# A change to a kernel

A Trainium2 kernel in Tile for eight cores. Each change is traced through the code before it is run; then its result is given, and at the end why.

## The inputs

From the reference program:

~~~python
kernel_name = 'mk_prb_d1_jaxref_r4_f7141c'
~~~

The reference program's inputs, by name, type and shape, before any split over the cores:

~~~text
L0_attn_input_tensor: bfloat16 [8, 512, 256]
L0_attn_ln_gamma: bfloat16 [256]
L0_attn_ln_beta: bfloat16 [256]
L0_attn_W_in: bfloat16 [256, 1160]
L0_attn_b_in: bfloat16 [1160]
L0_attn_A_log: bfloat16 [8]
L0_attn_D_skip: bfloat16 [8]
L0_attn_dt_bias: bfloat16 [8]
L0_attn_W_out: bfloat16 [512, 256]
L0_attn_b_out: bfloat16 [256]
L0_ffn_Wq: bfloat16 [256, 256]
L0_ffn_bq: bfloat16 [256]
L0_ffn_Wk: bfloat16 [256, 256]
L0_ffn_bk: bfloat16 [256]
L0_ffn_Wv: bfloat16 [256, 256]
L0_ffn_bv: bfloat16 [256]
L0_ffn_Wo: bfloat16 [256, 256]
L0_ffn_bo: bfloat16 [256]
L0_ffn_router_w: bfloat16 [256, 1]
L0_ffn_router_b: bfloat16 [1]
L0_ffn_W1: bfloat16 [4, 256, 1024]
L0_ffn_b1: bfloat16 [4, 1024]
L0_ffn_W2: bfloat16 [4, 1024, 256]
L0_ffn_b2: bfloat16 [4, 256]
L0_ffn_ln1_g: bfloat16 [256]
L0_ffn_ln1_b: bfloat16 [256]
L0_ffn_ln2_g: bfloat16 [256]
L0_ffn_ln2_b: bfloat16 [256]
~~~

## The kernel

This version passes the check below. Parts that the changes do not touch are left out, as marked.

~~~python
from concourse import bass, mybir
from concourse.bass import MemoryType
from concourse.libnrt import PhysicalAddress, physical_to_logical_core_id
from concourse.replica_groups import get_dma_mask_from_physical
BF = mybir.dt.bfloat16
F32 = mybir.dt.float32
F16 = mybir.dt.float16
I32 = mybir.dt.int32
ACT = mybir.ActivationFunctionType
OP = mybir.AluOpType
AX = mybir.AxisListType
EPS = 1e-5
def input_shard_spec():
    return {"L0_attn_input_tensor": (("core_a", "core_b", "hbm"), None, None)}
def bc(ap, dim, n):
    s = list(ap.shape)
    return ap.unsqueeze(dim).broadcast_to(s[:dim] + [n] + s[dim:])
def to_rank0(arm):
    rank = arm.logical % 8
    chip = arm.pa.phys - arm.pa.phys % 8
    (dst,) = [c for c in range(chip, chip + 8) if physical_to_logical_core_id(c, arm.node_id_4) == arm.logical - rank]
    pa = PhysicalAddress.from_phys(dst, node_id=arm.node_id_4)
    return rank, pa, (0xFFFF if rank == 0 else get_dma_mask_from_physical(arm.pa.phys, dst))
def kernel(tc, ins, outs):
    nc = tc.nc
    V, S, T, G = nc.vector, nc.scalar, nc.tensor, nc.gpsimd
    A = {k[8:]: v for k, v in ins.items() if k.startswith("L0_attn_")}
    F = {k[7:]: v for k, v in ins.items() if k.startswith("L0_ffn_")}
# ... lines 29 to 32 left out
    with es:
        cst = es.enter_context(tc.tile_pool(name="cst", bufs=1))
        sm = es.enter_context(tc.tile_pool(name="sm", bufs=2))
        hp = es.enter_context(tc.tile_pool(name="hp", bufs=2))
        es_m = contextlib.ExitStack()
        es_a = contextlib.ExitStack()
        pha = es_a.enter_context(tc.tile_pool(name="pha", bufs=1))
        wk = es_a.enter_context(tc.tile_pool(name="wk", bufs=2))
        def ct(shape, dt, name):
            return cst.tile(shape, dt, name=name, tag=name)
        def at(shape, dt, name):
            return pha.tile(shape, dt, name=name, tag=name)
        one_bf = ct([128, 128], BF, "one_bf")
        V.memset(one_bf[:], 1.0)
        ident = ct([128, 128], BF, "ident")
        G.affine_select(out=ident[:], in_=one_bf[:], pattern=[[-1, 128]], compare_op=OP.is_equal, fill=0.0, base=0, channel_multiplier=1)
        hm = ct([128, 8], F32, "hm")
        V.memset(hm[:], 1.0)
        G.affine_select(out=hm[:], in_=hm[:], pattern=[[-16, 8]], compare_op=OP.is_ge, fill=0.0, base=0, channel_multiplier=1)
        G.affine_select(out=hm[:], in_=hm[:], pattern=[[16, 8]], compare_op=OP.is_ge, fill=0.0, base=15, channel_multiplier=-1)
        hmx = ct([128, 2], F32, "hmx")
        V.tensor_reduce(out=hmx[:], in_=hm[:].rearrange("p (i j) -> p j i", j=2), axis=AX.X, op=OP.add)
        nhalf = ct([128, 8], F32, "nhalf")
        V.memset(nhalf[:], -0.5)
        x_sb = ct([128, 4, 256], BF, "x_sb")
        def load_w(name, src, eng, kd, n):
            t = (at if name in ("win", "wq", "wkk", "wv", "wout") else ct)([128, kd, n], BF, name)
            eng.dma_start(out=t[:], in_=src.rearrange("(k p) n -> p k n", p=128))
            return t
        vr = ct([16, 128], BF, "vr")
        def row(r, src, n):
            nc.sync.dma_start(out=vr[r:r + n, :], in_=src.rearrange("(r c) -> r c", c=128))
        def bcast(name, src, n):
            t = ct([128, n], BF, name)
            nc.sync.dma_start(out=t[:], in_=bc(src, 0, 128))
            return t
        for tb in range(4):
            (nc.sync if tb % 2 == 0 else nc.scalar).dma_start(out=x_sb[:, tb, :], in_=x_in[0, tb * 128:(tb + 1) * 128, :])
        wq = load_w("wq", F["Wq"][:, :], nc.scalar, 2, 256)
        wkk = load_w("wkk", F["Wk"][:, :], nc.scalar, 2, 256)
        row(0, A["ln_gamma"][:], 2)
        row(2, A["ln_beta"][:], 2)
        row(6, F["bq"][:], 2)
        row(8, F["bk"][:], 2)
        row(10, F["bv"][:], 2)
        row(4, A["b_in"][1024:1152], 1)
        nc.sync.dma_start(out=vr[5:6, 0:64], in_=A["b_in"][1088:1152].unsqueeze(0))
        nc.sync.dma_start(out=vr[5:6, 64:128], in_=A["b_in"][1024:1088].unsqueeze(0))
        win = at([128, 2, 1160], BF, "win")
        nc.sync.dma_start(out=win[:, :, 1024:1160], in_=A["W_in"][:, 1024:1160].rearrange("(k p) n -> p k n", p=128))
        dtb_b = bcast("dtb_b", A["dt_bias"][:], 8)
        binc_b = bcast("binc_b", A["b_in"][1024:1160], 136)
        alog_b = bcast("alog_b", A["A_log"][:], 8)
        vr2 = ct([32, 128], BF, "vr2")
        wv = load_w("wv", F["Wv"][:, :], nc.sync, 2, 256)
        nc.sync.dma_start(out=win[:, :, 512:1024], in_=A["W_in"][:, 512:1024].rearrange("(k p) n -> p k n", p=128))
        dsk_b = bcast("dsk_b", A["D_skip"][:], 8)
        bin_b = bcast("bin_b", A["b_in"][512:1024], 512)
        brow = ct([128, 1024], BF, "brow")
        G.memset(brow[:], 0.0)
        nc.sync.dma_start(out=brow[0:1, 0:512], in_=A["b_in"][0:512].unsqueeze(0))
# ... lines 94 to 98 left out
        nc.sync.dma_start(out=brow[1:2, 768:1024], in_=F["ln2_b"][:].unsqueeze(0))
        g1_b = bcast("g1_b", F["ln1_g"][:], 256)
        b1l_b = bcast("b1l_b", F["ln1_b"][:], 256)
        g2_b = bcast("g2_b", F["ln2_g"][:], 256)
        rw_b = bcast("rw_b", F["router_w"].rearrange("a b -> (a b)"), 256)
        nc.sync.dma_start(out=vr2[:], in_=F["b1"].rearrange("e (r c) -> (e r) c", c=128))
# ... lines 105 to 117 left out
        G.affine_select(out=row0[:], in_=one_bf[:], pattern=[[0, 128]], compare_op=OP.is_ge, fill=0.0, base=0, channel_multiplier=-1)
        row1 = ct([128, 128], BF, "row1")
        G.affine_select(out=row1[:], in_=one_bf[:], pattern=[[0, 128]], compare_op=OP.is_ge, fill=0.0, base=1, channel_multiplier=-1)
        tri_bf = ct([128, 128], BF, "tri_bf")
        G.affine_select(out=tri_bf[:], in_=one_bf[:], pattern=[[1, 128]], compare_op=OP.is_ge, fill=0.0, base=0, channel_multiplier=-1)
        tri_h = ct([128, 128], F16, "tri_h")
        G.affine_select(out=tri_h[:], in_=one_h[:], pattern=[[1, 128]], compare_op=OP.is_ge, fill=0.0, base=0, channel_multiplier=-1)
        u_h = ct([128, 128], F16, "u_h")
        G.affine_select(out=u_h[:], in_=one_h[:], pattern=[[-1, 128]], compare_op=OP.is_gt, fill=0.0, base=0, channel_multiplier=1)
        def ln_stats(src, name, n):
            st = ct([128, n, 6], F32, name + "st")
            mv = ct([128, n, 2], F32, name + "mv")
            for i in range(n):
                V.bn_stats(out=st[:, i, :], in_=src(i))
            for i in range(n):
                V.bn_aggr(out=mv[:, i, :], in_=st[:, i, :])
            return mv
        psA = es_a.enter_context(tc.tile_pool(name="psA", bufs=4, space=MemoryType.PSUM))
        psS = es_a.enter_context(tc.tile_pool(name="psS", bufs=2, space=MemoryType.PSUM))
        def pA(dt=F32, n=512):
            return psA.tile([128, n], dt, name="pA", tag="pA")
        def warm(n):
            wm = pA()
            for i in range(n):
                T.matmul(wm[:, 0:128], lhsT=one_bf[:], rhs=one_bf[:], start=True, stop=True)
# ... lines 143 to 146 left out
        V.tensor_scalar(out=ve[:, 0:4], in0=mv[:, :, 1], scalar1=EPS, scalar2=None, op0=OP.add)
        V.scalar_tensor_tensor(out=ve[:, 4:8], in0=ve[:, 0:4], scalar=EPS, in1=mv[:, :, 1], op0=OP.mult, op1=OP.add)
        S.activation(out=ve[:], in_=ve[:], func=ACT.Ln)
        S.activation(out=rs[:], in_=ve[:], func=ACT.Exp, scale=-0.5)
# ... lines 151 to 157 left out
        def do_nmb(i):
            V.tensor_scalar(out=nmb[:, i, :], in0=x_sb[:, i, :], scalar1=mv[:, i, 0:1], scalar2=rs[:, 4 + i:5 + i], op0=OP.subtract, op1=OP.mult)
# ... lines 160 to 162 left out
        for kd in range(2):
            pt = pA(BF, 1024)
            for tb in range(4):
                T.transpose(pt[:, tb * 128:(tb + 1) * 128], xnb[:, tb, kd * 128:(kd + 1) * 128], ident[:])
            if kd == 0:
                S.copy(out=xT[:, kd, :], in_=pt[:, 0:512])
            else:
                V.tensor_copy(out=xT[:, kd, :], in_=pt[:, 0:512])
        for i in range(1, 4):
            do_nmb(i)
        vc = ct([128, 16], F32, "vc")
        pt = pA(BF, 1024)
        T.transpose(pt[:, 0:12], vr[0:12, :], ident[0:12, 0:12])
        V.tensor_copy(out=vc[:, 0:12], in_=pt[:, 0:12])
        b1c = ct([128, 32], F32, "b1c")
        def do_b1c():
            pt = pA(BF, 1024)
            T.transpose(pt[:, 0:32], vr2[:], ident[0:32, 0:32])
            V.tensor_copy(out=b1c[:], in_=pt[:, 0:32])
        bq4 = ct([128, 2], F32, "bq4")
        V.tensor_scalar(out=bq4[:], in0=vc[:, 6:8], scalar1=0.25, scalar2=None, op0=OP.mult)
        qT = at([128, 2, 512], BF, "qT")
        kz = at([128, 2, 2, 512], BF, "kz")
        bkm = ct([128, 2, 2], F32, "bkm")
        for j in range(2):
            V.tensor_scalar(out=bkm[:, j, :], in0=vc[:, 8:10], scalar1=hmx[:, j:j + 1], scalar2=None, op0=OP.mult)
        vaug = at([128, 4, 16, 17], BF, "vaug")
        G.memset(vaug[:, :, :, 16:17], 1.0)
        def proj_fm(w, m):
            p = pA()
            for kd in range(2):
                T.matmul(p[:], lhsT=w[:, kd, m * 128:(m + 1) * 128], rhs=xT[:, kd, :], start=(kd == 0), stop=(kd == 1))
            return p
        def do_q(m):
            p = proj_fm(wq, m)
            def post():
                S.activation(out=qT[:, m, :], in_=p[:], func=ACT.Identity, bias=bq4[:, m:m + 1], scale=0.25)
            act_q.append(post)
        def do_k(m):
            p = proj_fm(wkk, m)
            def mask(j):
                V.tensor_scalar(out=kz[:, j, m, :], in0=p[:], scalar1=hmx[:, j:j + 1], scalar2=bkm[:, j, m:m + 1], op0=OP.mult, op1=OP.add)
            mask(0)
            return lambda: mask(1)
        def do_v(kb):
            p = pA()
            for kd in range(2):
                T.matmul(p[:, 0:256], lhsT=xT[:, kd, kb * 128:(kb + 1) * 128], rhs=wv[:, kd, :], start=(kd == 0), stop=(kd == 1))
            src = p[:, 0:256].rearrange("p (h d) -> p h d", d=16)
            V.tensor_copy(out=vaug[:, kb, :, 0:16], in_=src)
        def do_uT():
            for kd in range(2):
                pt = pA(BF, 1024)
                for tb in range(4):
                    T.transpose(pt[:, tb * 128:(tb + 1) * 128], nmb[:, tb, kd * 128:(kd + 1) * 128], ident[:])
                if kd == 0:
                    V.tensor_scalar(out=uT[:, kd, :], in0=pt[:, 0:512], scalar1=vc[:, kd:kd + 1], scalar2=vc[:, 2 + kd:3 + kd], op0=OP.mult, op1=OP.add)
                else:
                    S.activation(out=uT[:, kd, :], in_=pt[:, 0:512], func=ACT.Identity, scale=vc[:, kd:kd + 1], bias=vc[:, 2 + kd:3 + kd])
        for i in range(4):
            G.tensor_scalar(out=xn[:, i, :], in0=x_sb[:, i, :], scalar1=mv[:, i, 0:1], scalar2=rs[:, i:i + 1], op0=OP.subtract, op1=OP.mult)
# ... lines 224 to 228 left out
        G.tensor_tensor(out=dI[:], in0=bc(ident[:], 1, 8), in1=bc(dsk_b[:], 2, 128), op=OP.mult)
# ... lines 230 to 236 left out
        def do_dt():
            V.tensor_tensor(out=dbias[:], in0=binc_b[:, 128:136], in1=dtb_b[:], op=OP.add)
            for tb in range(4):
                p = pA()
                for kd in range(2):
                    T.matmul(p[:, 0:136], lhsT=uT[:, kd, tb * 128:(tb + 1) * 128], rhs=win[:, kd, 1024:1160], start=(kd == 0), stop=(kd == 1))
                V.tensor_tensor(out=dtp[:, tb, :], in0=p[:, 128:136], in1=dbias[:], op=OP.add)
                V.tensor_tensor(out=btm[:, tb, 0:64], in0=p[:, 0:64], in1=binc_b[:, 0:64], op=OP.add)
            V.scalar_tensor_tensor(out=dab[:], in0=dtf, scalar=-1.0, in1=dtf, op0=OP.mult, op1=OP.min)
            S.activation(out=dab[:], in_=dab[:], func=ACT.Exp)
            S.activation(out=dab[:], in_=dab[:], func=ACT.Ln, bias=1.0)
        def do_dt2():
            V.scalar_tensor_tensor(out=dtv[:].rearrange("p a b -> p (a b)"), in0=dtf, scalar=0.0, in1=dab[:], op0=OP.max, op1=OP.add)
            V.tensor_tensor(out=dtt[:], in0=dtv[:], in1=bc(aneg[:], 1, 4), op=OP.mult)
            V.tensor_scalar(out=dta[:], in0=dtt[:], scalar1=-1.0, scalar2=-60000.0, op0=OP.mult, op1=OP.max)
        def do_dec():
            pd = pA()
            dflat = dta[:].rearrange("p a b -> p (a b)")
            T.matmul(pd[:, 0:32], lhsT=tri_h[:], rhs=dflat, start=True, stop=True)
            T.matmul(pd[:, 32:64], lhsT=u_h[:], rhs=dflat, start=True, stop=True)
            T.matmul(pd[:, 64:96], lhsT=one_h[:], rhs=dflat, start=True, stop=True)
            S.preload_act_table_set("exp_and_others")
            S.activation(out=dec[:].rearrange("p a b c -> p (a b c)"), in_=pd[:, 0:96], func=ACT.Exp)
        attn = ct([128, 4, 256], BF, "attn")
        aT = ct([128, 2, 512], BF, "aT")
        x1 = ct([128, 4, 256], F32, "x1")
        x1T = ct([128, 2, 512], BF, "x1T")
        keys = ct([128, 4], F32, "keys")
        msk = ct([128, 4, 4], F32, "msk")
        l1 = ct([128, 4, 2], F32, "l1")
        rs1 = ct([128, 4], F32, "rs1")
        def ln1_t(tb, ps, on_act):
            pt = ps(BF, 1024)
            for kd in range(2):
                T.transpose(pt[:, kd * 128:(kd + 1) * 128], attn[:, tb, kd * 128:(kd + 1) * 128], ident[:])
            for kd in range(2):
                if on_act and kd:
                    S.activation(out=aT[:, kd, tb * 128:(tb + 1) * 128], in_=pt[:, kd * 128:(kd + 1) * 128], func=ACT.Identity, bias=vc[:, 10 + kd:11 + kd])
                else:
                    V.tensor_scalar(out=aT[:, kd, tb * 128:(tb + 1) * 128], in0=pt[:, kd * 128:(kd + 1) * 128], scalar1=vc[:, 10 + kd:11 + kd], scalar2=None, op0=OP.add)
        def ln1_w(tb, ps):
            p = ps()
            T.matmul(p[:, 0:256], lhsT=row0[:], rhs=brow[:, 512:768], start=True, stop=False)
            for kd in range(2):
                T.matmul(p[:, 0:256], lhsT=aT[:, kd, tb * 128:(tb + 1) * 128], rhs=wo[:, kd, :], start=False, stop=(kd == 1))
            V.tensor_tensor(out=x1[:, tb, :], in0=p[:, 0:256], in1=xn[:, tb, :], op=OP.add)
            st = sm.tile([128, 6], F32, name="st", tag="st")
            V.bn_stats(out=st[:], in_=x1[:, tb, :])
            V.bn_aggr(out=l1[:, tb, :], in_=st[:])
        def rstd(dst, mvs, n):
            v2 = sm.tile([128, 4], F32, name="v2", tag="v2")
            V.tensor_scalar(out=v2[:, 0:n], in0=mvs, scalar1=EPS, scalar2=None, op0=OP.add)
            G.tensor_tensor(out=dst, in0=v2[:, 0:n], in1=nhalf[:, 0:n], op=OP.pow)
        def ln1_n(tb, on_act):
            V.scalar_tensor_tensor(out=x1[:, tb, :], in0=x1[:, tb, :], scalar=l1[:, tb, 0:1], in1=g1_b[:], op0=OP.subtract, op1=OP.mult)
            V.scalar_tensor_tensor(out=x1[:, tb, :], in0=x1[:, tb, :], scalar=rs1[:, tb:tb + 1], in1=b1l_b[:], op0=OP.mult, op1=OP.add)
            x1b = sm.tile([128, 256], BF, name="x1b", tag="x1b")
            if on_act:
                S.copy(out=x1b[:], in_=x1[:, tb, :])
            else:
                G.tensor_copy(out=x1b[:], in_=x1[:, tb, :])
            return x1b
        def ln1_x(tb, ps, x1b, on_act):
            pt = ps(BF, 1024)
            for kd in range(2):
                T.transpose(pt[:, kd * 128:(kd + 1) * 128], x1b[:, kd * 128:(kd + 1) * 128], ident[:])
            dst = x1T[:, :, tb * 128:(tb + 1) * 128]
            src = pt[:, 0:256].rearrange("p (k t) -> p k t", k=2)
            if on_act:
                S.copy(out=dst, in_=src)
            else:
                V.tensor_copy(out=dst, in_=src)
            kj = sm.tile([128, 256], F32, name="kj", tag="kj")
            V.scalar_tensor_tensor(out=kj[:], in0=x1[:, tb, :], scalar=1.0, in1=rw_b[:], op0=OP.mult, op1=OP.mult, accum_out=keys[:, tb:tb + 1])
        def router(half):
            hs = slice(half * 2, half * 2 + 2)
            kk = sm.tile([128, 2], F32, name="kk", tag="kk")
            V.tensor_scalar(out=kk[:], in0=keys[:, hs], scalar1=rb_b[:, 0:1], scalar2=None, op0=OP.add)
            ki = sm.tile([128, 2], I32, name="ki", tag="ki")
            kf = sm.tile([128, 2], F32, name="kf", tag="kf")
            gt = sm.tile([128, 2], F32, name="gt", tag="gt")
            V.tensor_copy(out=ki[:], in_=kk[:])
            V.tensor_copy(out=kf[:], in_=ki[:])
            V.tensor_tensor(out=gt[:], in0=kf[:], in1=kk[:], op=OP.is_gt)
            V.tensor_tensor(out=ki[:], in0=kf[:], in1=gt[:], op=OP.subtract)
            V.tensor_scalar(out=ki[:], in0=ki[:], scalar1=3, scalar2=None, op0=OP.bitwise_and)
            V.tensor_copy(out=kf[:], in_=ki[:])
            for e in range(4):
                V.tensor_scalar(out=msk[:, e, hs], in0=kf[:], scalar1=float(e), scalar2=None, op0=OP.is_equal)
        act_q = []
        def flush(n=99):
            for _ in range(min(n, len(act_q))):
                act_q.pop(0)()
        wcb = at([128, 2, 128], BF, "wcb")
        G.tensor_copy(out=wcb[:, :, 0:64], in_=win[:, :, 1088:1152])
        G.tensor_copy(out=wcb[:, :, 64:128], in_=win[:, :, 1024:1088])
# ... lines 333 to 335 left out
        def do_bc():
            p = pA()
            for kd in range(2):
                T.matmul(p[:], lhsT=win[:, kd, 1024:1152], rhs=uT[:, kd, :], start=(kd == 0), stop=(kd == 1))
            V.tensor_scalar(out=bT[0:64, :], in0=p[0:64, :], scalar1=vc[0:64, 4:5], scalar2=None, op0=OP.add)
            p = pA()
            for kd in range(2):
                T.matmul(p[:], lhsT=wcb[:, kd, :], rhs=uT[:, kd, :], start=(kd == 0), stop=(kd == 1))
            V.tensor_scalar(out=cT[:], in0=p[:], scalar1=vc[:, 5:6], scalar2=None, op0=OP.add)
# ... lines 345 to 349 left out
        def hv(ap):
            return ap.rearrange("p (h d) -> p h d", d=64)
        def do_xs(tb):
            if tb == 0:
                V.tensor_tensor(out=ded[:], in0=dec[:, 1], in1=dtv[:], op=OP.mult)
            p = pA()
            for kd in range(2):
                T.matmul(p[:], lhsT=uT[:, kd, tb * 128:(tb + 1) * 128], rhs=win[:, kd, 512:1024], start=(kd == 0), stop=(kd == 1))
            V.tensor_tensor(out=xs[:, tb, :], in0=p[:], in1=bin_b[:], op=OP.add)
            G.tensor_tensor(out=hv(dtx[:, tb, :]), in0=hv(xs[:, tb, :]), in1=bc(dtv[:, tb, :], 2, 64), op=OP.mult)
            G.tensor_tensor(out=hv(dtxe[:, tb, :]), in0=hv(xs[:, tb, :]), in1=bc(ded[:, tb, :], 2, 64), op=OP.mult)
        def do_z(tb):
            p = pA()
            T.matmul(p[:], lhsT=row0[:], rhs=brow[:, 0:512], start=True, stop=False)
            for kd in range(2):
                T.matmul(p[:], lhsT=uT[:, kd, tb * 128:(tb + 1) * 128], rhs=win[:, kd, 0:512], start=False, stop=(kd == 1))
            def post():
                th = wk.tile([128, 512], BF, name="th", tag="th")
                S.activation(out=th[:], in_=p[:], func=ACT.Tanh, scale=0.5)
                V.scalar_tensor_tensor(out=sz[:, tb, :], in0=th[:], scalar=1.0, in1=p[:], op0=OP.add, op1=OP.mult)
            act_q.append(post)
        yT = at([128, 4, 512], BF, "yT")
        ss = {"bf": None, "f": None}
        drs = {}
        def do_dr(c):
            drs[c] = wk.tile([128, 8, 128], F16, name="dr", tag="dr")
            G.tensor_tensor(out=drs[c][:], in0=bc(tri_h[:], 1, 8), in1=bc(dta[:, c, :], 2, 128), op=OP.mult)
# ... lines 377 to 380 left out
        def do_gm(c):
            cs = slice(c * 128, (c + 1) * 128)
            pg = pA()
            T.matmul(pg[:, 0:128], lhsT=bT[:, cs], rhs=cT[:, cs], start=True, stop=True)
            gms[c] = wk.tile([128, 128], BF, name="gm", tag="gm")
            V.tensor_tensor(out=gms[c][:], in0=pg[:, 0:128], in1=tri_bf[:], op=OP.mult)
        def do_L(c, hh):
            if hh == 0:
                Ls[c] = wk.tile([128, 8, 128], BF, name="L", tag="L")
                Ms[c] = wk.tile([128, 8, 128], BF, name="M", tag="M")
            L, M = Ls[c], Ms[c]
            pl = pA()
            T.matmul(pl[:], lhsT=u_h[:], rhs=drs[c][:, hh * 4:hh * 4 + 4, :].rearrange("p a b -> p (a b)"), start=True, stop=True)
            def post():
                S.activation(out=L[:, hh * 4:hh * 4 + 4, :].rearrange("p a b -> p (a b)"), in_=pl[:], func=ACT.Exp)
                V.tensor_tensor(out=M[:, hh * 4:hh * 4 + 4, :], in0=L[:, hh * 4:hh * 4 + 4, :], in1=bc(gms[c][:], 1, 4), op=OP.mult)
            act_q.append(post)
        yis = {}
        def do_yi(c):
            pi = pA()
            T.matmul(pi[:], lhsT=cT[:, c * 128:(c + 1) * 128], rhs=ss["bf"][:], start=True, stop=True)
            yis[c] = wk.tile([128, 512], BF, name="yi", tag="yi")
            V.tensor_tensor(out=hv(yis[c][:]), in0=hv(pi[:]), in1=bc(dec[:, 0, c, :], 2, 64), op=OP.mult)
        def do_y(c):
            py = pA()
            for h in range(8):
                hs = slice(h * 64, (h + 1) * 64)
                T.matmul(py[:, hs], lhsT=Ms[c][:, h, :], rhs=dtx[:, c, hs], start=True, stop=False)
                T.matmul(py[:, hs], lhsT=dI[:, h, :], rhs=xs[:, c, hs], start=False, stop=True)
            y = ys[c] = wk.tile([128, 512], BF, name="y", tag="y")
            if c == 0:
                V.tensor_tensor(out=y[:], in0=py[:], in1=sz[:, c, :], op=OP.mult)
            else:
                V.tensor_tensor(out=y[:], in0=py[:], in1=yis[c][:], op=OP.add)
                V.tensor_tensor(out=y[:], in0=y[:], in1=sz[:, c, :], op=OP.mult)
        def do_yT(c):
            pt = pA(BF, 1024)
            for j in range(4):
                T.transpose(pt[:, j * 128:(j + 1) * 128], ys[c][:, j * 128:(j + 1) * 128], ident[:])
            act_q.append(lambda: S.mul(out=yT[:, :, c * 128:(c + 1) * 128], in_=pt[:, 0:512].rearrange("p (j t) -> p j t", j=4), mul=0.5))
        def do_state(c):
            ps = pA()
            T.matmul(ps[:], lhsT=btm[:, c, :], rhs=dtxe[:, c, :], start=True, stop=True)
            nf = wk.tile([128, 512], F32, name="st_f", tag="st_f")
            nb = wk.tile([128, 512], BF, name="st_bf", tag="st_bf")
            if ss["f"] is None:
                V.tensor_copy(out=nf[:], in_=ps[:])
            else:
                tmp = wk.tile([128, 512], F32, name="sttmp", tag="sttmp")
                G.tensor_tensor(out=hv(tmp[:]), in0=hv(ss["f"][:]), in1=bc(dec[:, 2, c, :], 2, 64), op=OP.mult)
                V.tensor_tensor(out=nf[:], in0=tmp[:], in1=ps[:], op=OP.add)
            G.tensor_copy(out=nb[:], in_=nf[:])
            ss["f"], ss["bf"] = nf, nb
        base = ct([128, 4, 256], F32, "base")
        xx = at([128, 4, 256], F32, "xx")
        def do_xx(i):
            G.tensor_tensor(out=xx[:, i, :], in0=x_sb[:, i, :], in1=xn[:, i, :], op=OP.add)
        def do_base(tb):
            p = pA()
            T.matmul(p[:, 0:256], lhsT=row1[:], rhs=brow[:, 768:1024], start=True, stop=False)
            for j in range(4):
                T.matmul(p[:, 0:256], lhsT=yT[:, j, tb * 128:(tb + 1) * 128], rhs=wout[:, j, :], start=False, stop=(j == 3))
            do_xx(tb)
            V.tensor_tensor(out=base[:, tb, :], in0=p[:, 0:256], in1=xx[:, tb, :], op=OP.add)
        o_sb = ct([128, 4, 2, 4, 2], F32, "o_rz")
        ptp = es_a.enter_context(tc.tile_pool(name="ptp", bufs=6))
# ... lines 447 to 449 left out
        bint = ct([1, 1], I32, "bint")
        def check_z(half):
            z = o_sb[:, half * 2:half * 2 + 2].rearrange("p a b c d -> p (a b c d)")
            V.tensor_reduce(out=lim[:, half, 0:1], in_=z, axis=AX.X, op=OP.max)
            V.tensor_reduce(out=lim[:, half, 1:2], in_=z, axis=AX.X, op=OP.min)
            V.tensor_scalar(out=bad[:, half:half + 1], in0=lim[:, half, 1:2], scalar1=1e-30, scalar2=None, op0=OP.is_lt)
            V.scalar_tensor_tensor(out=badb[:, half:half + 1], in0=lim[:, half, 0:1], scalar=1e20, in1=bad[:, half:half + 1], op0=OP.is_gt, op1=OP.add)
        def flag():
            pz = pA()
            for half in range(2):
                T.matmul(pz[0:1, 0:1], lhsT=one_bf[:, 0:1], rhs=badb[:, half:half + 1], start=(half == 0), stop=(half == 1))
            V.tensor_copy(out=bint[:], in_=pz[0:1, 0:1])
        def do_scores(half, m, j, kp):
            sc = [psS.tile([128, 2, 2, 256], F32, name="sc", tag="sc") for _ in range(2)]
# ... lines 464 to 469 left out
            for a in range(2):
                pt = ptp.tile([128, 2, 2, 256], BF, name="pt", tag="pt")
# ... lines 472 to 476 left out
            return pts
        def do_pv(half, m, j, pts):
            op = pA()
            o = op[:, 0:136].rearrange("p (q i c) -> p q i c", q=2, i=4)
            for i in range(4):
                for q in range(2):
                    for kb in range(4):
                        T.matmul(o[:, q, i, :], lhsT=pts[kb // 2][i // 2][:, i % 2, kb % 2, q * 128:(q + 1) * 128], rhs=vaug[:, kb, m * 8 + 2 * i + j, :], start=(kb == 0), stop=(kb == 3))
            qs = slice(half * 2, half * 2 + 2)
            rz = o_sb[:, qs, m, :, j]
            V.reciprocal(out=rz, in_=o[:, :, :, 16])
            V.tensor_tensor(out=attn[:, qs, m * 128:(m + 1) * 128].rearrange("p q (i j d) -> p q i j d", j=2, d=16)[:, :, :, j, :], in0=o[:, :, :, 0:16], in1=bc(rz, 3, 16), op=OP.mult)
            if m == 1 and j == 1 and half == 0:
                check_z(half)
        def relu(out, p, col, on_act):
            if on_act:
                S.activation(out=out, in_=p, func=ACT.Relu, bias=col)
            else:
                V.tensor_scalar(out=out, in0=p, scalar1=col, scalar2=0.0, op0=OP.add, op1=OP.max)
        def ffn0(e):
            box = {}
            def up(f2, late=False):
                if f2 == 0:
                    box["h"] = hp.tile([128, 8, 256], BF, name="hT", tag="hT")
                hT = box["h"]
                p = pA()
                for i in range(2):
                    f = f2 * 2 + i
                    for kd in range(2):
                        T.matmul(p[:, i * 256:(i + 1) * 256], lhsT=w1[:, e, kd, f * 128:(f + 1) * 128], rhs=x1T[:, kd, 0:256], start=(kd == 0), stop=(kd == 1))
                for i in range(2):
                    f = f2 * 2 + i
                    r = (hT[:, f, :], p[:, i * 256:(i + 1) * 256], b1c[:, e * 8 + f:e * 8 + f + 1])
                    if late:
                        relu(*r, True)
                    elif i == 0 and f2 % 2 == 0:
                        act_q.append(lambda r=r: relu(*r, True))
                    else:
                        relu(*r, False)
            def down(q):
                hT = box["h"]
                p = pA()
                T.matmul(p[:, 0:256], lhsT=row0[:], rhs=b2r[:, e * 256:(e + 1) * 256], start=True, stop=False)
                for f in range(8):
                    T.matmul(p[:, 0:256], lhsT=hT[:, f, q * 128:(q + 1) * 128], rhs=w2[:, e, f, :], start=False, stop=(f == 7))
                V.scalar_tensor_tensor(out=x1[:, q, :], in0=p[:, 0:256], scalar=msk[:, e, q:q + 1], in1=x1[:, q, :], op0=OP.mult, op1=OP.add)
            return [lambda late=False: up(0, late), lambda late=False: up(1, late), lambda late=False: up(2, late), lambda late=False: up(3, late), lambda: down(0), lambda: down(1)]
        def ln1_blk(tb, ps, on_act):
            box = []
            return [
                lambda: ln1_t(tb, ps, on_act),
                lambda: (ln1_w(tb, ps), rstd(rs1[:, tb:tb + 1], l1[:, tb:tb + 1, 1], 1)),
                lambda: box.append(ln1_n(tb, on_act)),
                lambda: ln1_x(tb, ps, box[0], on_act),
            ]
        def ln1(half, ps, on_act):
            blk = [ln1_blk(half * 2 + q, ps, on_act) for q in range(2)]
            return [lambda i=i: (blk[0][i](), blk[1][i]()) for i in range(4)] + [lambda: router(half)]
        def pF(dt=F32, n=1024):
            return psS.tile([128, 2 * n if dt == BF else 1024], dt, name="sc", tag="sc")
        def safe_softmax():
            rv = nc.values_load(bint[0:1, 0:1], min_val=0, max_val=256)
            kh = at([128, 2, 512], BF, "kh")
            qs = at([128, 2, 128], BF, "qs")
# ... lines 541 to 545 left out
            a_s = at([128, 256], BF, "a_s")
            aTs = at([128, 2, 128], BF, "aTs")
            x1s = at([128, 256], F32, "x1s")
            sts = at([128, 6], F32, "sts")
# ... lines 550 to 555 left out
            with tc.If(rv > 0, preferred_fallthrough_block=False):
# ... lines 557 to 560 left out
                with tc.For_i(0, 16, 1) as hd:
# ... lines 562 to 565 left out
                    with tc.For_i(0, 4, 1) as qb:
# ... lines 567 to 571 left out
                        S.activation(out=pf[:, 0:512], in_=sc[:, 0:512], func=ACT.Exp, bias=nm[:, 0:1])
                        tp = pF(BF)
                        for kb in range(4):
                            T.transpose(tp[:, kb * 128:(kb + 1) * 128], pf[:, kb * 128:(kb + 1) * 128], ident[:])
                        V.tensor_copy(out=pf[:, 512:1024], in_=tp[:, 0:512])
                        o = pF()
                        for kb in range(4):
                            T.matmul(o[:, 0:17], lhsT=pf[:, 512 + kb * 128:512 + (kb + 1) * 128], rhs=vs[:, kb, :], start=(kb == 0), stop=(kb == 3))
                        V.reciprocal(out=rz[:], in_=o[:, 16:17])
                        V.tensor_scalar(out=attn[:].rearrange("p q d -> p (q d)")[:, bass.ds(qb * 256 + hd * 16, 16)], in0=o[:, 0:16], scalar1=rz[:, 0:1], scalar2=None, op0=OP.mult)
                with tc.For_i(0, 4, 1) as tb:
                    V.tensor_copy(out=a_s[:], in_=attn[:, bass.ds(tb, 1), :].rearrange("p a d -> p (a d)"))
                    tp = pF(BF)
                    for kd in range(2):
                        T.transpose(tp[:, kd * 128:(kd + 1) * 128], a_s[:, kd * 128:(kd + 1) * 128], ident[:])
                    for kd in range(2):
                        V.tensor_scalar(out=aTs[:, kd, :], in0=tp[:, kd * 128:(kd + 1) * 128], scalar1=vc[:, 10 + kd:11 + kd], scalar2=None, op0=OP.add)
                    p = pF()
                    T.matmul(p[:, 0:256], lhsT=row0[:], rhs=brow[:, 512:768], start=True, stop=False)
                    for kd in range(2):
                        T.matmul(p[:, 0:256], lhsT=aTs[:, kd, :], rhs=wo[:, kd, :], start=False, stop=(kd == 1))
                    V.tensor_tensor(out=x1s[:], in0=p[:, 0:256], in1=xn[:, bass.ds(tb, 1), :].rearrange("p a d -> p (a d)"), op=OP.add)
                    V.bn_stats(out=sts[:], in_=x1s[:])
                    V.bn_aggr(out=l1s[:, 0:2], in_=sts[:])
                    V.tensor_scalar(out=l1s[:, 2:3], in0=l1s[:, 1:2], scalar1=EPS, scalar2=None, op0=OP.add)
                    G.tensor_tensor(out=l1s[:, 3:4], in0=l1s[:, 2:3], in1=nhalf[:, 0:1], op=OP.pow)
                    V.scalar_tensor_tensor(out=x1s[:], in0=x1s[:], scalar=l1s[:, 0:1], in1=g1_b[:], op0=OP.subtract, op1=OP.mult)
                    V.scalar_tensor_tensor(out=x1s[:], in0=x1s[:], scalar=l1s[:, 3:4], in1=b1l_b[:], op0=OP.mult, op1=OP.add)
                    V.tensor_copy(out=a_s[:], in_=x1s[:])
                    V.tensor_copy(out=x1[:, bass.ds(tb, 1), :].rearrange("p a d -> p (a d)"), in_=x1s[:])
                    tp = pF(BF)
                    for kd in range(2):
                        T.transpose(tp[:, kd * 128:(kd + 1) * 128], a_s[:, kd * 128:(kd + 1) * 128], ident[:])
                    V.tensor_copy(out=x1T[:, :, bass.ds(tb * 128, 128)], in_=tp[:, 0:256].rearrange("p (k t) -> p k t", k=2))
                    V.scalar_tensor_tensor(out=kjs[:], in0=x1s[:], scalar=1.0, in1=rw_b[:], op0=OP.mult, op1=OP.mult, accum_out=keys[:, bass.ds(tb, 1)])
                router(0)
                with tc.For_i(0, 4, 1) as e:
                    acc = pF()
                    for q in range(2):
                        T.matmul(acc[:, q * 512:q * 512 + 256], lhsT=row0[:], rhs=b2r[:, bass.ds(e * 256, 256)], start=True, stop=False)
                    with tc.For_i(0, 8, 1) as f:
                        V.tensor_copy(out=w1s[:], in_=w1[:, bass.ds(e, 1), :, bass.ds(f * 128, 128)].rearrange("p a k n -> p (a k) n"))
                        V.tensor_copy(out=w2s[:], in_=w2[:].rearrange("p e f n -> p (e f n)")[:, bass.ds(e * 2048 + f * 256, 256)])
# ... lines 615 to 620 left out
                    for q in range(2):
                        T.matmul(acc[:, q * 512:q * 512 + 256], lhsT=row0[:], rhs=zz[:], start=False, stop=True)
                        V.scalar_tensor_tensor(out=x1[:, q, :], in0=acc[:, q * 512:q * 512 + 256], scalar=msk[:].rearrange("p e t -> p (e t)")[:, bass.ds(e * 4 + q, 1)], in1=x1[:, q, :], op0=OP.mult, op1=OP.add)
        ff = [ffn0(e) for e in range(4)]
        def P(fn, *a):
            return lambda: fn(*a)
        def L2(c):
            return lambda: (do_L(c, 0), do_L(c, 1), do_dr(c + 1) if c < 3 else None)
        def xg(c):
            return lambda: (do_xs(c), do_gm(c))
        la = ln1(0, pA, False)
        plan = [
            [P(warm, 14), do_dt],
            [do_dt2, P(do_v, 0), P(do_v, 1), P(do_v, 2), P(do_v, 3), do_bc, do_dec, P(do_dr, 0), P(do_xs, 0)],
            [P(do_gm, 0), lambda: do_k(1)(), P(do_q, 1), L2(0)],
            [xg(1), P(do_z, 0)],
            [P(do_y, 0), L2(1)],
            [P(do_state, 0), xg(2), P(do_yT, 0), P(do_z, 1)],
            [P(do_yi, 1), P(do_y, 1), P(do_base, 0), L2(2), do_b1c],
            [P(do_state, 1), xg(3), P(do_yT, 1), P(do_z, 2)],
            [P(do_yi, 2), P(do_y, 2), la[0], P(do_base, 1), L2(3)],
            [la[1], P(do_state, 2), P(do_yT, 2), P(do_z, 3)],
            [la[2], P(do_yi, 3), P(do_y, 3), P(do_base, 2)],
            [la[3], ff[0][0], ff[0][1], ff[0][2], la[4], P(do_yT, 3)],
            [ff[0][3], ff[0][4], P(do_base, 3), ff[1][0], ff[1][1], ff[1][2]],
            [ff[0][5], ff[1][3], ff[2][0], ff[2][1]],
            [ff[1][4], ff[2][2], ff[2][3]],
            [ff[1][5], ff[3][0], ff[3][1]],
        ]
        warm(8)
        do_q(0)
        flush()
        k1 = do_k(0)
        do_uT()
        k1()
        S.activation(out=aneg[:], in_=alog_b[:], func=ACT.Exp)
        es_m.close()
        es_m.enter_context(tc.manual_schedule(engines=man))
        steps = [(half, m, j, kp) for half in range(2) for m in range(2) for j in range(2) for kp in range(2)]
        prev = None
        cur = []
        for s, (half, m, j, kp) in enumerate(steps):
            flush(1)
            cur.append(do_scores(half, m, j, kp))
            if prev is not None:
                do_pv(*prev)
                prev = None
            if kp == 1:
                prev = (half, m, j, cur)
                cur = []
            for f in plan[s]:
                f()
        flush()
        do_pv(*prev)
        b2, b3 = ln1_blk(2, pA, True), ln1_blk(3, pA, True)
        def late(f):
            return lambda: f(True)
        for f in [late(ff[3][2]), b2[0], b3[0], late(ff[3][3]), b2[1], b3[1], P(check_z, 1), ff[2][4], b2[2], b3[2], P(warm, 10), flag, ff[2][5], P(warm, 6), b2[3], ff[3][4], b3[3], ff[3][5], P(warm, 8)]:
            f()
        es_m.close()
        safe_softmax()
        es_a.close()
        psW = es.enter_context(tc.tile_pool(name="psW", bufs=3, space=MemoryType.PSUM))
        psB = es.enter_context(tc.tile_pool(name="psB", bufs=4, space=MemoryType.PSUM))
        def pB(dt=F32, n=512):
            return psB.tile([128, n], dt, name="pB", tag="pB")
# ... lines 687 to 689 left out
        def ffn1(tb, e):
            ts = slice(tb * 128, tb * 128 + 128)
            box = []
            def up():
                hT = hp.tile([128, 8, 256], BF, name="hT", tag="hT")
                box.append(hT)
                for f4 in range(2):
                    p = pB()
                    for i in range(4):
                        f = f4 * 4 + i
                        for kd in range(2):
                            T.matmul(p[:, i * 128:(i + 1) * 128], lhsT=w1[:, e, kd, f * 128:(f + 1) * 128], rhs=x1T[:, kd, ts], start=(kd == 0), stop=(kd == 1))
                    for i in range(4):
                        f = f4 * 4 + i
                        relu(hT[:, f, 0:128], p[:, i * 128:(i + 1) * 128], b1c[:, e * 8 + f:e * 8 + f + 1], f % 2 == 0)
            def down():
                hT = box[0]
                p = psW.tile([128, 256], F32, name="pW", tag="pW")
                T.matmul(p[:], lhsT=row0[:], rhs=b2r[:, e * 256:(e + 1) * 256], start=True, stop=False)
                for f in range(8):
                    T.matmul(p[:], lhsT=hT[:, f, 0:128], rhs=w2[:, e, f, :], start=False, stop=(f == 7))
                V.scalar_tensor_tensor(out=x1[:, tb, :], in0=p[:], scalar=msk[:, e, tb:tb + 1], in1=x1[:, tb, :], op0=OP.mult, op1=OP.add)
            return up, down
        every = ct([128, 4, 8, 256], BF, "every")
        cc = es.enter_context(tc.collective(replica_groups=[list(range(8))], shared_outs=[every[:]], sems=4))
        def ln2(tb):
            st = sm.tile([128, 6], F32, name="st", tag="st")
            V.bn_stats(out=st[:], in_=x1[:, tb, :])
            V.bn_aggr(out=l2[:, tb, :], in_=st[:])
            rstd(rs2[:, tb:tb + 1], l2[:, tb, 1:2], 1)
            V.scalar_tensor_tensor(out=x1[:, tb, :], in0=x1[:, tb, :], scalar=l2[:, tb, 0:1], in1=g2_b[:], op0=OP.subtract, op1=OP.mult)
            V.scalar_tensor_tensor(out=mine[:, tb, :], in0=x1[:, tb, :], scalar=rs2[:, tb:tb + 1], in1=base[:, tb, :], op0=OP.mult, op1=OP.add)
            for arm in tc.SwitchCoreId([mybir.EngineType.Pool]):
                rank, pa, mask = to_rank0(arm)
                cc.remote_dma(every[:, tb, rank, :], mine[:, tb, :], remote_sem=cc.sems[tb], pid=pa.pnc, routing_id=pa.rid, dma_engine_mask=mask)
            with tc.If(pid == 0):
                cc.wait_inc(cc.sems[tb], 96, acquire=[every[:, tb]])
                nc.sync.dma_start(out=outs[0][:, tb * 128:(tb + 1) * 128, :].rearrange("r p d -> p r d"), in_=every[:, tb])
        router(1)
        units = [(tb, *ffn1(tb, e)) for tb in (2, 3) for e in range(4)]
        units[0][1]()
        for n, (tb, up, down) in enumerate(units):
            if n + 1 < len(units):
                units[n + 1][1]()
            down()
# ... lines 735 to 741 left out
~~~

## The check

Each version is built for the chip and then run in the instruction-level simulator with its race detector on. The run must end, and the outputs must be finite and agree with the reference within bounds. A version can fail by a data race, a semaphore race, a deadlock, NaN or inf, wrong values, a read of memory that it has not written, or a refusal by the build. The simulator fills memory that was never written with NaN and refuses most reads of bytes that still belong to an earlier tile. Tile gives a tile its slot at its first write; tiles of one tag take their slots in the order in which the code first writes them, while other ready work may be reordered; a deadlock over slots is found when the kernel is built.

## Change 1, to the kernel above

~~~diff
--- before.py
+++ after.py
@@ -54,6 +54,9 @@
         V.tensor_reduce(out=hmx[:], in_=hm[:].rearrange("p (i j) -> p j i", j=2), axis=AX.X, op=OP.add)
         nhalf = ct([128, 8], F32, "nhalf")
         V.memset(nhalf[:], -0.5)
+        eidx = ct([128, 4, 2], F32, "eidx")
+        for e in range(4):
+            G.memset(eidx[:, e, :], float(e))
         x_sb = ct([128, 4, 256], BF, "x_sb")
         def load_w(name, src, eng, kd, n):
             t = (at if name in ("win", "wq", "wkk", "wv", "wout") else ct)([128, kd, n], BF, name)
@@ -74,7 +77,6 @@
         row(2, A["ln_beta"][:], 2)
         row(6, F["bq"][:], 2)
         row(8, F["bk"][:], 2)
-        row(10, F["bv"][:], 2)
         row(4, A["b_in"][1024:1152], 1)
         nc.sync.dma_start(out=vr[5:6, 0:64], in_=A["b_in"][1088:1152].unsqueeze(0))
         nc.sync.dma_start(out=vr[5:6, 64:128], in_=A["b_in"][1024:1088].unsqueeze(0))
@@ -84,6 +86,7 @@
         binc_b = bcast("binc_b", A["b_in"][1024:1160], 136)
         alog_b = bcast("alog_b", A["A_log"][:], 8)
         vr2 = ct([32, 128], BF, "vr2")
+        bv_b = bcast("bv_b", F["bv"][:], 256)
         wv = load_w("wv", F["Wv"][:, :], nc.sync, 2, 256)
         nc.sync.dma_start(out=win[:, :, 512:1024], in_=A["W_in"][:, 512:1024].rearrange("(k p) n -> p k n", p=128))
         dsk_b = bcast("dsk_b", A["D_skip"][:], 8)
@@ -172,8 +175,8 @@
             do_nmb(i)
         vc = ct([128, 16], F32, "vc")
         pt = pA(BF, 1024)
-        T.transpose(pt[:, 0:12], vr[0:12, :], ident[0:12, 0:12])
-        V.tensor_copy(out=vc[:, 0:12], in_=pt[:, 0:12])
+        T.transpose(pt[:, 0:10], vr[0:10, :], ident[0:10, 0:10])
+        V.tensor_copy(out=vc[:, 0:10], in_=pt[:, 0:10])
         b1c = ct([128, 32], F32, "b1c")
         def do_b1c():
             pt = pA(BF, 1024)
@@ -209,7 +212,7 @@
             for kd in range(2):
                 T.matmul(p[:, 0:256], lhsT=xT[:, kd, kb * 128:(kb + 1) * 128], rhs=wv[:, kd, :], start=(kd == 0), stop=(kd == 1))
             src = p[:, 0:256].rearrange("p (h d) -> p h d", d=16)
-            V.tensor_copy(out=vaug[:, kb, :, 0:16], in_=src)
+            V.tensor_tensor(out=vaug[:, kb, :, 0:16], in0=src, in1=bv_b[:].rearrange("p (h d) -> p h d", d=16), op=OP.add)
         def do_uT():
             for kd in range(2):
                 pt = pA(BF, 1024)
@@ -265,15 +268,13 @@
         msk = ct([128, 4, 4], F32, "msk")
         l1 = ct([128, 4, 2], F32, "l1")
         rs1 = ct([128, 4], F32, "rs1")
-        def ln1_t(tb, ps, on_act):
+        def ln1_t(half, ps):
             pt = ps(BF, 1024)
             for kd in range(2):
-                T.transpose(pt[:, kd * 128:(kd + 1) * 128], attn[:, tb, kd * 128:(kd + 1) * 128], ident[:])
-            for kd in range(2):
-                if on_act and kd:
-                    S.activation(out=aT[:, kd, tb * 128:(tb + 1) * 128], in_=pt[:, kd * 128:(kd + 1) * 128], func=ACT.Identity, bias=vc[:, 10 + kd:11 + kd])
-                else:
-                    V.tensor_scalar(out=aT[:, kd, tb * 128:(tb + 1) * 128], in0=pt[:, kd * 128:(kd + 1) * 128], scalar1=vc[:, 10 + kd:11 + kd], scalar2=None, op0=OP.add)
+                for q in range(2):
+                    c = (kd * 2 + q) * 128
+                    T.transpose(pt[:, c:c + 128], attn[:, half * 2 + q, kd * 128:(kd + 1) * 128], ident[:])
+            V.tensor_copy(out=aT[:, :, half * 256:(half + 1) * 256], in_=pt[:, 0:512].rearrange("p (k t) -> p k t", k=2))
         def ln1_w(tb, ps):
             p = ps()
             T.matmul(p[:, 0:256], lhsT=row0[:], rhs=brow[:, 512:768], start=True, stop=False)
@@ -287,14 +288,12 @@
             v2 = sm.tile([128, 4], F32, name="v2", tag="v2")
             V.tensor_scalar(out=v2[:, 0:n], in0=mvs, scalar1=EPS, scalar2=None, op0=OP.add)
             G.tensor_tensor(out=dst, in0=v2[:, 0:n], in1=nhalf[:, 0:n], op=OP.pow)
-        def ln1_n(tb, on_act):
+        def ln1_n(tb):
             V.scalar_tensor_tensor(out=x1[:, tb, :], in0=x1[:, tb, :], scalar=l1[:, tb, 0:1], in1=g1_b[:], op0=OP.subtract, op1=OP.mult)
-            V.scalar_tensor_tensor(out=x1[:, tb, :], in0=x1[:, tb, :], scalar=rs1[:, tb:tb + 1], in1=b1l_b[:], op0=OP.mult, op1=OP.add)
             x1b = sm.tile([128, 256], BF, name="x1b", tag="x1b")
-            if on_act:
-                S.copy(out=x1b[:], in_=x1[:, tb, :])
-            else:
-                G.tensor_copy(out=x1b[:], in_=x1[:, tb, :])
+            V.scalar_tensor_tensor(out=x1b[:], in0=x1[:, tb, :], scalar=rs1[:, tb:tb + 1], in1=b1l_b[:], op0=OP.mult, op1=OP.add)
+            G.tensor_scalar(out=x1[:, tb, :], in0=x1[:, tb, :], scalar1=rs1[:, tb:tb + 1], scalar2=None, op0=OP.mult)
+            G.tensor_tensor(out=x1[:, tb, :], in0=x1[:, tb, :], in1=b1l_b[:], op=OP.add)
             return x1b
         def ln1_x(tb, ps, x1b, on_act):
             pt = ps(BF, 1024)
@@ -321,8 +320,7 @@
             V.tensor_tensor(out=ki[:], in0=kf[:], in1=gt[:], op=OP.subtract)
             V.tensor_scalar(out=ki[:], in0=ki[:], scalar1=3, scalar2=None, op0=OP.bitwise_and)
             V.tensor_copy(out=kf[:], in_=ki[:])
-            for e in range(4):
-                V.tensor_scalar(out=msk[:, e, hs], in0=kf[:], scalar1=float(e), scalar2=None, op0=OP.is_equal)
+            V.tensor_tensor(out=msk[:, :, hs], in0=bc(kf[:], 1, 4), in1=eidx[:], op=OP.is_equal)
         act_q = []
         def flush(n=99):
             for _ in range(min(n, len(act_q))):
@@ -417,7 +415,12 @@
             pt = pA(BF, 1024)
             for j in range(4):
                 T.transpose(pt[:, j * 128:(j + 1) * 128], ys[c][:, j * 128:(j + 1) * 128], ident[:])
-            act_q.append(lambda: S.mul(out=yT[:, :, c * 128:(c + 1) * 128], in_=pt[:, 0:512].rearrange("p (j t) -> p j t", j=4), mul=0.5))
+            dst = yT[:, :, c * 128:(c + 1) * 128]
+            src = pt[:, 0:512].rearrange("p (j t) -> p j t", j=4)
+            if c < 2:
+                V.tensor_scalar(out=dst, in0=src, scalar1=0.5, scalar2=None, op0=OP.mult)
+            else:
+                act_q.append(lambda: S.mul(out=dst, in_=src, mul=0.5))
         def do_state(c):
             ps = pA()
             T.matmul(ps[:], lhsT=btm[:, c, :], rhs=dtxe[:, c, :], start=True, stop=True)
@@ -508,7 +511,7 @@
                     f = f2 * 2 + i
                     r = (hT[:, f, :], p[:, i * 256:(i + 1) * 256], b1c[:, e * 8 + f:e * 8 + f + 1])
                     if late:
-                        relu(*r, True)
+                        relu(*r, late == "act" or i == 0)
                     elif i == 0 and f2 % 2 == 0:
                         act_q.append(lambda r=r: relu(*r, True))
                     else:
@@ -521,17 +524,20 @@
                     T.matmul(p[:, 0:256], lhsT=hT[:, f, q * 128:(q + 1) * 128], rhs=w2[:, e, f, :], start=False, stop=(f == 7))
                 V.scalar_tensor_tensor(out=x1[:, q, :], in0=p[:, 0:256], scalar=msk[:, e, q:q + 1], in1=x1[:, q, :], op0=OP.mult, op1=OP.add)
             return [lambda late=False: up(0, late), lambda late=False: up(1, late), lambda late=False: up(2, late), lambda late=False: up(3, late), lambda: down(0), lambda: down(1)]
-        def ln1_blk(tb, ps, on_act):
-            box = []
-            return [
-                lambda: ln1_t(tb, ps, on_act),
-                lambda: (ln1_w(tb, ps), rstd(rs1[:, tb:tb + 1], l1[:, tb:tb + 1, 1], 1)),
-                lambda: box.append(ln1_n(tb, on_act)),
-                lambda: ln1_x(tb, ps, box[0], on_act),
-            ]
         def ln1(half, ps, on_act):
-            blk = [ln1_blk(half * 2 + q, ps, on_act) for q in range(2)]
-            return [lambda i=i: (blk[0][i](), blk[1][i]()) for i in range(4)] + [lambda: router(half)]
+            box = {}
+            def n(tb):
+                box[tb] = ln1_n(tb)
+            a, b = half * 2, half * 2 + 1
+            w = [lambda tb=tb: (ln1_w(tb, ps), rstd(rs1[:, tb:tb + 1], l1[:, tb:tb + 1, 1], 1)) for tb in (a, b)]
+            return {
+                "t": lambda: ln1_t(half, ps),
+                "w": lambda: (w[0](), w[1]()),
+                "n": lambda: (n(a), n(b)),
+                "x0": lambda: ln1_x(a, ps, box[a], on_act),
+                "x1": lambda: ln1_x(b, ps, box[b], on_act),
+                "r": lambda: router(half),
+            }
         def pF(dt=F32, n=1024):
             return psS.tile([128, 2 * n if dt == BF else 1024], dt, name="sc", tag="sc")
         def safe_softmax():
@@ -584,8 +590,7 @@
                     tp = pF(BF)
                     for kd in range(2):
                         T.transpose(tp[:, kd * 128:(kd + 1) * 128], a_s[:, kd * 128:(kd + 1) * 128], ident[:])
-                    for kd in range(2):
-                        V.tensor_scalar(out=aTs[:, kd, :], in0=tp[:, kd * 128:(kd + 1) * 128], scalar1=vc[:, 10 + kd:11 + kd], scalar2=None, op0=OP.add)
+                    V.tensor_copy(out=aTs[:].rearrange("p k t -> p (k t)"), in_=tp[:, 0:256])
                     p = pF()
                     T.matmul(p[:, 0:256], lhsT=row0[:], rhs=brow[:, 512:768], start=True, stop=False)
                     for kd in range(2):
@@ -605,6 +610,7 @@
                     V.tensor_copy(out=x1T[:, :, bass.ds(tb * 128, 128)], in_=tp[:, 0:256].rearrange("p (k t) -> p k t", k=2))
                     V.scalar_tensor_tensor(out=kjs[:], in0=x1s[:], scalar=1.0, in1=rw_b[:], op0=OP.mult, op1=OP.mult, accum_out=keys[:, bass.ds(tb, 1)])
                 router(0)
+                router(1)
                 with tc.For_i(0, 4, 1) as e:
                     acc = pF()
                     for q in range(2):
@@ -632,20 +638,20 @@
         plan = [
             [P(warm, 14), do_dt],
             [do_dt2, P(do_v, 0), P(do_v, 1), P(do_v, 2), P(do_v, 3), do_bc, do_dec, P(do_dr, 0), P(do_xs, 0)],
-            [P(do_gm, 0), lambda: do_k(1)(), P(do_q, 1), L2(0)],
-            [xg(1), P(do_z, 0)],
-            [P(do_y, 0), L2(1)],
-            [P(do_state, 0), xg(2), P(do_yT, 0), P(do_z, 1)],
-            [P(do_yi, 1), P(do_y, 1), P(do_base, 0), L2(2), do_b1c],
-            [P(do_state, 1), xg(3), P(do_yT, 1), P(do_z, 2)],
-            [P(do_yi, 2), P(do_y, 2), la[0], P(do_base, 1), L2(3)],
-            [la[1], P(do_state, 2), P(do_yT, 2), P(do_z, 3)],
-            [la[2], P(do_yi, 3), P(do_y, 3), P(do_base, 2)],
-            [la[3], ff[0][0], ff[0][1], ff[0][2], la[4], P(do_yT, 3)],
-            [ff[0][3], ff[0][4], P(do_base, 3), ff[1][0], ff[1][1], ff[1][2]],
-            [ff[0][5], ff[1][3], ff[2][0], ff[2][1]],
-            [ff[1][4], ff[2][2], ff[2][3]],
-            [ff[1][5], ff[3][0], ff[3][1]],
+            [lambda: do_k(1)(), P(do_q, 1), P(do_gm, 0)],
+            [L2(0), P(do_z, 0)],
+            [xg(1)],
+            [P(do_state, 0), P(do_y, 0), P(do_z, 1)],
+            [L2(1), P(do_yT, 0)],
+            [xg(2), P(do_yi, 1), P(do_base, 0)],
+            [P(do_state, 1), P(do_y, 1), P(do_z, 2), la["t"]],
+            [la["w"], L2(2), P(do_yT, 1)],
+            [la["n"], xg(3), P(do_yi, 2), P(do_base, 1)],
+            [P(do_state, 2), P(do_y, 2), P(do_z, 3), do_b1c, la["x0"], la["x1"]],
+            [ff[0][0], ff[0][1], la["r"], L2(3), P(do_yT, 2)],
+            [ff[0][2], ff[0][3], P(do_yi, 3), P(do_base, 2)],
+            [ff[0][4], P(do_y, 3), ff[1][0]],
+            [ff[0][5], P(do_yT, 3), ff[1][1], ff[1][2]],
         ]
         warm(8)
         do_q(0)
@@ -672,10 +678,11 @@
                 f()
         flush()
         do_pv(*prev)
-        b2, b3 = ln1_blk(2, pA, True), ln1_blk(3, pA, True)
-        def late(f):
-            return lambda: f(True)
-        for f in [late(ff[3][2]), b2[0], b3[0], late(ff[3][3]), b2[1], b3[1], P(check_z, 1), ff[2][4], b2[2], b3[2], P(warm, 10), flag, ff[2][5], P(warm, 6), b2[3], ff[3][4], b3[3], ff[3][5], P(warm, 8)]:
+        lb = ln1(1, pA, True)
+        def late(f, how="split"):
+            return lambda: f(how)
+        for f in [late(ff[1][3], "act"), lb["t"], late(ff[2][0], "act"), lb["w"], P(check_z, 1), ff[1][4], lb["n"], late(ff[2][1], "act"), ff[1][5], flag, late(ff[2][2], "act"), lb["x0"], lb["x1"], P(do_base, 3),
+                  late(ff[2][3]), late(ff[3][0]), lb["r"], ff[2][4], late(ff[3][1]), ff[2][5], late(ff[3][2]), late(ff[3][3]), ff[3][4], ff[3][5]]:
             f()
         es_m.close()
         safe_softmax()
@@ -725,7 +732,6 @@
             with tc.If(pid == 0):
                 cc.wait_inc(cc.sems[tb], 96, acquire=[every[:, tb]])
                 nc.sync.dma_start(out=outs[0][:, tb * 128:(tb + 1) * 128, :].rearrange("r p d -> p r d"), in_=every[:, tb])
-        router(1)
         units = [(tb, *ffn1(tb, e)) for tb in (2, 3) for e in range(4)]
         units[0][1]()
         for n, (tb, up, down) in enumerate(units):
~~~

### Trace

1. Hunks in order.
- New constant `eidx` [128,4,2] F32, plane e filled with e by GpSimd.
- The `row(10, F["bv"][:], 2)` load goes; `bv_b` [128,256] BF arrives by broadcast DMA.
- The `vr` transpose and `vc` copy shrink from 12 to 10 columns.
- `do_v` adds `bv_b`.
- `ln1_t` takes a half: four transposes into one pA bank, one copy to `aT`.
- `ln1_n` writes `x1b` on VectorE, then GpSimd finishes `x1`.
- `router` writes `msk` in one operation.
- `do_yT` uses VectorE for c < 2.
- `up` splits its late relus; `ln1` returns a dict.
- `safe_softmax` copies `aTs` without bias and adds `router(1)`.
- `plan`, the tail and the place of `router(1)` change.

2. Does any read of `vc[:, 10:12]` survive? The printed readers were `ln1_t` and the `aTs` loop, and both are replaced. What remains reads columns 0 to 9: uT 0..3, cT and bT 4..5, bq 6..7, bk 8..9. Rows 0..9 of `vr` are all loaded, and the transpose uses a matching `ident[0:10, 0:10]`. Ten bf16 columns are an even count, so every transposed pair fills an aligned word.

3. Is the moved bias the same sum? `vaug[..., 0:16]` becomes v + bv while column 16 stays 1, so o/z = attn + bv. Each half gets the bias once. The operation has one PSUM input, `src`, and one SBUF input, [128,16,16] against [128,16,16]. `bv_b` is written by its DMA before `do_v` is traced in plan[1]. How `vs` is filled in `safe_softmax` is left out; no guess is made.

4. `ln1_t`: c = 0, 128, 256, 384 for (kd,q) = (0,0), (0,1), (1,0), (1,1). The view `"p (k t) -> p k t", k=2` is [128,2,256], and the destination `aT[:, :, half * 256:(half + 1) * 256]` has the same shape. `ln1_w(tb)` then reads columns tb*128, which lie in that half. 512 bf16 are 1 KiB, inside one bank.

5. `ln1_n`: can GpSimd overwrite `x1` before VectorE has read it for `x1b`? Both name `x1[:, tb, :]`, so Tile orders the write after the read. The two GpSimd operations then compute x1*rs + b1l, with only SBUF operands. `ln1_x` reads `x1` afterwards for `keys`, again a tracked dependency. Each half holds two `x1b` tiles, and the tag has two slots; the later half comes after both transposes of the first.

6. `msk[:, :, hs]` is [128,4,2], `bc(kf[:], 1, 4)` is [128,4,2] and so is `eidx`. All of `eidx` is written, in e = 0..3. Expert e gets kf == e, as before. `router(1)` now runs in the tail after `lb["x0"]` and `lb["x1"]` wrote keys 2 and 3, and again in the fallback after its `keys` loop. Its results live in `cst`, which survives `es_a.close()`.

7. Plan: 2 kept rows plus 14 new ones give 16, one per entry of `steps`. Half 0 ends at s=7, its last `do_pv` runs at s=8, and `la["t"]` is in plan[8] after it. `attn` half 0 is complete.

8. Producers through the middle trips: q1 is queued in plan[2] and popped at s=3, before m=1 starts at s=4. gm0 (plan 2) precedes L2(0) (plan 3). state0 (5) precedes yi1 (7), state1 (8) precedes yi2 (10), state2 (11) precedes yi3 (13). yT0 (6) and yT1 (9) are written at once on VectorE before base0 (7) and base1 (10). `b1c` (11) precedes the first relu (12). msk (12) precedes `ff[0][4]` (14).

9. wk slots, two per tag: dr2 (6) follows the L0 matmuls (3), gm2 (7) follows the L0 posts, y2 (11) reuses y0 after yT0 (6), y3 (14) reuses y1 after yT1 (9), yi3 (13) follows y1 (8). M3's slot was last read by y1. All are freed earlier in code order.

10. Are queued posts run before their readers? The printed `flush(1)` pops one per step, and lines in `do_scores` are left out. The old plan bounds them: plan[11] queued ff00, ff02 and yT3, and plan[12] read all three through `ff[0][4]` and `do_base(3)`. Step 12 therefore popped at least three.

11. New queue lengths: plan[3] leaves L00, L01, z0 (three), read by y0 two steps later. plan[9] leaves two. plan[12] leaves f00, L30, L31 and yT2, which is four, and plan[13] calls `do_base(2)`, which reads yT2. With exactly three pops at s=13, base2 would read `yT` columns 256:384 before any write. With four or a full drain it is sound. Nothing printed fixes the count; the old plan never queued more than three. This stays open as a possible fault, not a shown one.

12. PSUM slots there: f00, L30, L31 and yT2 hold four of four pA banks; ff01 has freed its own through two direct VectorE relus. The next pA tile is in plan[13], after at least one pop at s=13 releases f00. Each release precedes the next request in code order, so no cycle forms.

13. Tail: `flush()` and the last `do_pv` come first. `ff[1][3]` precedes `ff[1][4]`. hT has two slots: ff2's first write follows `ff[0][5]` (plan 15), and ff3's follows `ff[1][5]`. `ff[2][4]` follows `ff[2][3]`. `flag` follows `check_z(1)`, and half 0 was checked at s=8. `do_base(3)` follows the flushed yT3, with `xx` still in an open pool. `late == "act" or i == 0` gives a boolean in each case.

14. Weighing: every printed producer precedes its reader, slots free in order, and growth is 544 bytes per partition. The riskiest new access is yT2 in `do_base(2)`; the step-12 evidence shows that the queue was drained of everything it held, though only to three. If that drain is complete the version passes; if it stops at three, base2 meets unwritten NaN first. The forecast leans to a pass.

Verdict before the run: it passes the check (chance of passing: 66 in 100).

### Result

The version passed the check.

## Why change 1 passed

A near version read memory that it had not written, or went out of bounds:

~~~text
concourse.bass_interp.WorkerFailure: Worker process crashed during simulation: 1 (exit code 1), 2 (exit code 1), 3 (exit code 1), 4 (exit code 1), 5 (exit code 1), 6 (exit code 1), 7 (exit code 1), 8 (exit code 1)
Worker 1 raised RuntimeError: Attempt to read data for sbuf tensor hT_1530 (id: 182) accessed memory that's potentially conflicting with
- hT_1318 (line 503, id: 170)
(The other workers' errors are in this exception's `raised`, and on stderr.)
~~~

From that version to this one:

~~~diff
--- before.py
+++ after.py
@@ -512,5 +512,5 @@
                     r = (hT[:, f, :], p[:, i * 256:(i + 1) * 256], b1c[:, e * 8 + f:e * 8 + f + 1])
                     if late:
-                        relu(*r, True)
+                        relu(*r, late == "act" or i == 0)
                     elif i == 0 and f2 % 2 == 0:
                         act_q.append(lambda r=r: relu(*r, True))
@@ -680,10 +680,9 @@
         do_pv(*prev)
         lb = ln1(1, pA, True)
-        def late(f):
-            return lambda: f(True)
-        for f in [late(ff[1][3]), lb["t"], late(ff[2][0]), lb["w"], P(check_z, 1), ff[1][4], lb["n"], late(ff[2][1]), ff[1][5], flag, late(ff[2][2]), lb["x0"], lb["x1"], P(do_base, 3),
-                  ff[2][3], ff[3][0], lb["r"], ff[2][4], ff[3][1], ff[2][5], ff[3][2], ff[3][3], ff[3][4], ff[3][5]]:
+        def late(f, how="split"):
+            return lambda: f(how)
+        for f in [late(ff[1][3], "act"), lb["t"], late(ff[2][0], "act"), lb["w"], P(check_z, 1), ff[1][4], lb["n"], late(ff[2][1], "act"), ff[1][5], flag, late(ff[2][2], "act"), lb["x0"], lb["x1"], P(do_base, 3),
+                  late(ff[2][3]), late(ff[3][0]), lb["r"], ff[2][4], late(ff[3][1]), ff[2][5], late(ff[3][2]), late(ff[3][3]), ff[3][4], ff[3][5]]:
             f()
-        flush()
         es_m.close()
         safe_softmax()
~~~

The weak place is the tail, which now holds all four `up` steps of expert 3. In `up`, a falsy `late` with `i == 0 and f2 % 2 == 0` only appends the relu to `act_q`, and nothing in the printed tail pops that queue.

The near version called `ff[3][0]` and `ff[3][2]` without `late`. Two relus, for f = 0 and f = 4, stayed queued while `ff[3][4]` and `ff[3][5]` issued matmuls on `hT[:, f, ...]`. Its `flush()` stood after the whole list. Tile orders accesses as traced, so the matmuls for f = 0 and f = 4 had no earlier write of those columns to depend on.

The message fits: a read of `hT_1530` met bytes of `hT_1318`. Line 503, counted back from the diff's line 512, is the `hp.tile` call in `up` of `ffn0`, and with `bufs=2` expert 3 takes the slot of expert 1. The message names no expert, but only expert 3 was read with columns still unwritten, so these are those two tiles.

Here every tail `up` goes through `late(...)`, and `relu(*r, late == "act" or i == 0)` emits the relu at once on either engine. All eight columns are written before `down` reads them. Nothing is queued, so no closing `flush()` is needed.

The kernel before the change issued `ff[3][0]` in the plan, drained it with the `flush()` before the tail, and ran `late(ff[3][2])`. The rule comes from the code: a deferred write must be popped before its reader is traced.

On a chip. No chip run of this version is shown, and a pass in the simulator leaves that open.

The trace in hindsight. The forecast was right. Step 13 lists the tail's order and says the relu selector "gives a boolean in each case", but never states the deciding point: a truthy `late` bypasses `act_q`, and no pop follows in the tail. It checks `ff[2][4]` after `ff[2][3]` but not expert 3's `down` against its own relus. The real risk is therefore closed only in part.

Steps 10 to 12 and 14 rest on pops in `do_scores`, whose lines are left out. The recount agrees: plan[12] queues f00, L30, L31 and yT2, four in all. The pass settles the open doubt in the simulator: yT2 was written before `do_base(2)`, so the fourth post was popped in time.

To carry over. When a step that may defer its write to a queue is moved past the last pop of that queue, check for each of its branches that the write is emitted before the reader is traced; a flush after the reader does not help.
